# A change to a kernel

A Trainium2 kernel in Tile. Each change is traced through the code before it is run; then its result is given, and at the end why.

## The inputs

From the reference program:

~~~python
kernel_name = 'mk_gnn_resnorm_d1_gnn_r8_36cd62'
_drawn_inputs = setup_inputs
def setup_inputs(seed: int=0):
    np.random.seed(seed)
    _w = jnp.asarray
    def _rec_inputs():
        import jax
        import jax.numpy as jnp
        _gk = jax.random.key(seed)
        x = -0.000202 + 1 * jax.random.normal(jax.random.fold_in(_gk, 1), (12500, 128), jnp.float32)
        _s = jax.random.randint(jax.random.fold_in(_gk, 2), (100000,), 0, 12500, jnp.int32)
        _d = jax.random.randint(jax.random.fold_in(_gk, 3), (100000,), 0, 12500, jnp.int32)
        _loop = jnp.arange(12500, dtype=jnp.int32)
        src = jnp.concatenate([_s, _d, _loop])
        dst = jnp.concatenate([_d, _s, _loop])
        _o = jnp.argsort(dst, stable=True)
        src = src[_o]
        dst = dst[_o]
        edge_attr_128 = -4.21973e-05 + 0.999841 * jax.random.normal(jax.random.fold_in(_gk, 11), (212500, 128), jnp.float32)
        return (x, src, dst, edge_attr_128)
    x, src, dst, edge_attr_128 = _rec_inputs()
    def _L0_gnn_setup():
        import jax, jax.numpy as jnp
        import numpy as np
        NUM_HEADS = 8
        BN_EPS = 1e-05
        ATTN_EPS = 1e-06
        key = jax.random.key(seed)
        N, E, D = (6250, 75000, 128)
        ks = jax.random.split(key, 7)
        s = 1.0 / np.sqrt(D).astype(np.float32)
        return {'x': jax.random.normal(ks[0], (N, D), jnp.float32), 'edge_attr': jax.random.normal(ks[1], (E, D), jnp.float32), 'WQ': jax.random.normal(ks[2], (D, D), jnp.float32) * s, 'WK': jax.random.normal(ks[3], (D, D), jnp.float32) * s, 'WV': jax.random.normal(ks[4], (D, D), jnp.float32) * s, 'WE': jax.random.normal(ks[5], (D, D), jnp.float32) * s, 'bn_gamma': jnp.ones((D,), jnp.float32), 'bn_beta': jnp.zeros((D,), jnp.float32), 'edge_index': jax.random.randint(ks[6], (2, E), 0, N, dtype=jnp.int32)}
    _L0_gnn_all = _L0_gnn_setup()
    _L0_gnn_in = {k: v for k, v in _L0_gnn_all.items() if k in ('WQ', 'WK', 'WV', 'WE', 'bn_gamma', 'bn_beta')}
    del _L0_gnn_all
    return {'x': x, 'src': src, 'dst': dst, 'edge_attr_128': edge_attr_128, 'L0_gnn_WQ': _L0_gnn_in['WQ'], 'L0_gnn_WK': _L0_gnn_in['WK'], 'L0_gnn_WV': _L0_gnn_in['WV'], 'L0_gnn_WE': _L0_gnn_in['WE'], 'L0_gnn_bn_gamma': _L0_gnn_in['bn_gamma'], 'L0_gnn_bn_beta': _L0_gnn_in['bn_beta']}
def setup_inputs(seed=0):
    import zlib
    import numpy as np
    out = dict(_drawn_inputs(seed))
    spreads = {'L0_gnn_bn_gamma': (1.0, 0.2), 'L0_gnn_bn_beta': (0.0, 0.1)}
    factors = {}
    for name, (base, spread) in spreads.items():
        noise = np.random.default_rng([zlib.crc32(name.encode()), seed]).standard_normal(out[name].shape)
        drawn = base * np.exp(spread * noise) if base else spread * noise
        out[name] = jnp.asarray(drawn.astype(out[name].dtype))
    for name, factor in factors.items():
        out[name] = (out[name] * factor).astype(out[name].dtype)
    return out
~~~

## The kernel

This version passes the check below.

~~~python
from contextlib import ExitStack
import concourse.bass as bass
import concourse.tile as tile
from concourse import mybir
from concourse.bass import ds
from concourse._compat import with_exitstack
F32 = mybir.dt.float32
BF16 = mybir.dt.bfloat16
U8 = mybir.dt.uint8
I32 = mybir.dt.int32
AF = mybir.ActivationFunctionType
OP = mybir.AluOpType
AX = mybir.AxisListType
ET = mybir.EngineType
P = 128
H = 8
DH = 16
W = P + H
G = 8
U = 4
WN = 64
CH = 512
NSLOT = 8
NX = 8
EARLY = 4
RUN = 64
FIRST_ROW = 8
ROW_LAG = 3
ROW_STREAMS = (("SP", 16), ("ACT", 12))
RQ = 4
LAST = [3, 2]
def plan(N, T):
    n, r = divmod(T - sum(LAST), U)
    sizes = [U] * n + [r] * (r > 0) + list(LAST)
    assert n > 1 and len(sizes) % 2 == 0
    starts = [sum(sizes[:g]) for g in range(len(sizes))]
    cuts = list(range(0, N - 64, CH)) + [N - 64, N]
    due = {}
    thr = [0.0] * len(sizes)
    for j, c in enumerate(cuts[1:]):
        need = (c + (64 if c < N - CH else 24)) * T
        g = next((g for g, t in enumerate(starts) if t * N >= need), None)
        if g is not None:
            due.setdefault(g, []).append(j)
            thr[g] = float(c)
    return sizes, starts, cuts, due, thr
def row_plan(sizes):
    full = sizes.count(U) // 2
    used, plan_ = set(), []
    for _, n in ROW_STREAMS:
        groups, end = [], 0
        while True:
            end += P
            g = FIRST_ROW + -(-end // n) - 1 + ROW_LAG
            while g in used:
                g += 1
            if g >= full:
                break
            used.add(g)
            groups.append(g)
        plan_.append(groups)
    return plan_
def row_table(sp, sizes, starts):
    import numpy as np
    out = []
    for (_, n), groups in zip(ROW_STREAMS, row_plan(sizes)):
        ids = np.concatenate([sp[:, starts[2 * g] + G - 1] for g in groups])
        blocks = -(-len(ids) // (P * n))
        pad = np.zeros((blocks * P * n,), np.int32)
        pad[:len(ids)] = ids
        out.append(pad.reshape(blocks, P, n).transpose(1, 0, 2).reshape(P, blocks * n))
    return np.ascontiguousarray(np.concatenate(out, axis=1))
@with_exitstack
def gnn_kernel(
    ctx: ExitStack,
    tc: tile.TileContext,
    x: bass.AP,
    xT: bass.AP,
    src: bass.AP,
    rsrc: bass.AP,
    dst: bass.AP,
    dstb: bass.AP,
    eaT: bass.AP,
    wq: bass.AP,
    wk: bass.AP,
    wv: bass.AP,
    we: bass.AP,
    gamma: bass.AP,
    beta: bass.AP,
    thr: bass.AP,
    out: bass.AP,
    slow_only: bool = False,
):
    nc = tc.nc
    N, D = out.shape
    T = src.shape[1]
    NW = dstb.shape[1]
    usizes, ustarts, cuts, due, _ = plan(N, T)
    NG = NW // 2
    sizes = [usizes[2 * g] + usizes[2 * g + 1] for g in range(NG)]
    starts = [ustarts[2 * g] for g in range(NG)]
    NCH = len(cuts) - 1
    assert D == P and NW == len(usizes)
    ctx.enter_context(tc.manual_schedule())
    consts = ctx.enter_context(tc.tile_pool(name="consts", bufs=1))
    dram = ctx.enter_context(tc.tile_pool(name="dram", bufs=1, space=bass.MemoryType.DRAM))
    rows = ctx.enter_context(tc.tile_pool(name="rows", bufs=1))
    lps = ExitStack()
    pps = ExitStack()
    psp = pps.enter_context(tc.tile_pool(name="psum", bufs=1, space=bass.MemoryType.PSUM))
    wp = lps.enter_context(tc.tile_pool(name="work", bufs=2))
    tps = ExitStack()
    tab = tps.enter_context(tc.tile_pool(name="table", bufs=1))
    late = []
    kvd = dram.tile([N, 2 * P], F32, name="kvd")
    relT = dram.tile([T, P], BF16, name="relT")
    small_ps = psp.tile([P, 4, P], F32, name="ps_m", bufs=1)
    sum_ps = psp.tile([P, 4 * P], F32, name="ps_a", bufs=1)
    iota_ps, spare_ps = small_ps[:, 2, :], sum_ps[:, W:W + P]
    def exp_ps(g):
        c = (g % 2) * G * H
        return small_ps[:, 3, c:c + G * H].rearrange("p (t h) -> p t h", h=H)
    nxg = min(NX, sum(k == G for k in sizes))
    srcs = consts.tile([P, T], I32, name="srcs")
    nc.scalar.dma_start(srcs[:, :nxg * G], src[:, :nxg * G])
    w_kv = consts.tile([P, 2 * P], F32, name="w_kv")
    nc.sync.dma_start(w_kv[:, :P], wk)
    nc.sync.dma_start(w_kv[:, P:], wv)
    hx = consts.tile([P, N + P], F32, name="hx")
    cut = RUN * U
    loaded = [0]
    def load_xT(upto):
        while loaded[0] < min(upto, N):
            c = loaded[0]
            n = min(512 if c < 1024 else 1024, N - c)
            nc.sync.dma_start(hx[:, c:c + n], xT[:, c:c + n])
            loaded[0] += n
    load_xT(1024)
    base_i = consts.tile([P, NW], I32, name="base_i")
    rel_i = consts.tile([P, T], I32, name="rel_i")
    rel = rel_i.bitcast(F32)
    w_q = consts.tile([P, P], F32, name="w_q")
    w_e = consts.tile([P, P], F32, name="w_e")
    gb = consts.tile([P, 2], F32, name="gb")
    def load_rest():
        nc.scalar.dma_start(base_i, bass.AP(tensor=dstb.tensor, offset=dstb.offset, ap=[[0, P], [1, NW]]))
        nc.scalar.dma_start(rel_i[:, :cut], dst[:, :cut])
        nc.scalar.dma_start(row_ids, rsrc)
        nc.scalar.dma_start(w_q, wq)
        nc.scalar.dma_start(w_e, we)
        nc.scalar.dma_start(srcs[:, nxg * G:cut], src[:, nxg * G:cut])
    def load_last():
        nc.scalar.dma_start(rel_i[:, cut:], dst[:, cut:])
        nc.scalar.dma_start(srcs[:, cut:], src[:, cut:])
        nc.scalar.dma_start(gb[:, 0:1], gamma)
        nc.scalar.dma_start(gb[:, 1:2], beta)
    io_i = wp.tile([P, 4, P], I32, name="xt", bufs=2)[:, 0, :]
    nc.gpsimd.iota(io_i, pattern=[[1, P]], base=0, channel_multiplier=0)
    pi_i = consts.tile([P, 1], I32, name="pi_i")
    nc.gpsimd.iota(pi_i, pattern=[[0, 1]], base=0, channel_multiplier=1)
    nc.vector.tensor_copy(iota_ps, io_i)
    piota = consts.tile([P, 1], F32, name="piota")
    nc.vector.tensor_copy(piota, pi_i)
    ident = consts.tile([P, P], F32, name="ident")
    nc.vector.tensor_scalar(ident, iota_ps, piota, None, op0=OP.is_equal)
    wiota = consts.tile([P, 1], F32, name="wiota")
    nc.vector.tensor_copy(wiota[:WN], piota[:WN])
    nc.vector.tensor_scalar(wiota[WN:], piota[WN:], float(-WN), None, op0=OP.add)
    cent = consts.tile([P, P], F32, name="cent")
    nc.vector.tensor_scalar(cent, ident, -1.0 / P, None, op0=OP.add)
    ones = consts.tile([P, 1], F32, name="ones")
    nc.vector.memset(ones, 1.0)
    ones_row = consts.tile([1, P], F32, name="ones_row")
    nc.vector.memset(ones_row, 1.0)
    eps = consts.tile([P, 1], F32, name="eps")
    nc.vector.memset(eps, 1e-5)
    nc.vector.memset(hx[:, N:], 0.0)
    stats = consts.tile([P, NCH, 6], F32, name="stats")
    KV, XG, SLOT, PAIR = {}, {}, {}, {}
    free = list(range(NSLOT))
    pending = list(range(nxg, NG))
    table = [False]
    steady = [False]
    def slot(i):
        return rows.tile([P, 2 * G * P], F32, name=f"slot{i}")
    def kv_view(g, t):
        SLOT[g] = t[0]
        v = t[1].rearrange("p (g d) -> p g d", d=2 * P)
        KV[g] = lambda a, b, c, n=P: (v[:, a:b, c:c + n] if g not in by_row or b < G else
                                      by_row[g][:, :, c:c + n])
    def gather(out, table, e):
        return nc.gpsimd.indirect_dma_start(out=out, out_offset=None, in_=table,
                                            in_offset=bass.IndirectOffsetOnAxis(ap=srcs[:, e:e + 1], axis=0))
    queued = []
    def issue(n=0):
        while len(queued) > n:
            f, *a = queued.pop(0)
            f(*a)
    def pace(step):
        if queued:
            f, *a = queued.pop(0)
            tc.add_manual_dep(f(*a).ins, step.ins.name,
                              mybir.DependencyInfo(mybir.DependencyClass.Sync, mybir.DependencyReason.DATA),
                              reason="pace")
    by_row, fill = {}, {}
    cols = 0
    for (by, n), groups in zip(ROW_STREAMS, row_plan(usizes)):
        tot = len(groups) * P
        for q in range(-(-tot // n)):
            at = (q % P, cols + q // P * n, min(n, tot - q * n))
            fill[by, FIRST_ROW + q] = at + (groups, q * n)
        cols += -(-tot // (P * n)) * n
        by_row.update({g: None for g in groups})
    row_ids = consts.tile([P, cols], I32, name="row_ids")
    kvb = kvd.bitcast(U8).rearrange("n d -> (n d)")
    def parts(g, a, b):
        return [(a, b - 1), (b - 1, b)] if g in by_row and b == G else [(a, b)]
    def fetch_rows(by, g):
        if (by, g) not in fill:
            return
        p, c, n, groups, at = fill[by, g]
        engine, eng = (ET.SP, nc.sync) if by == "SP" else (ET.Activation, nc.scalar)
        _, offs = nc.values_load_multi_w_load_instructions(
            row_ids[p:p + 1, c:c + n], engines=(engine,), min_val=0, max_val=(N - 1) * 8 * P,
            skip_runtime_bounds_check_because="node ids")
        for r, off in enumerate(offs, at):
            k = groups[r // P]
            if r % P == 0:
                by_row[k] = late[0].tile([P, 1, 2 * P], F32, name="byrow_" + by, bufs=2)
            eng.dma_start(by_row[k][r % P:r % P + 1, 0, :].bitcast(U8), kvb[ds(off, 8 * P)].unsqueeze(0))
    def load_kv():
        while free and pending and table[0]:
            g = pending.pop(0)
            i = free.pop(0)
            kv_view(g, (i, slot(i)))
            for j in range(sizes[g] - (g in by_row)):
                queued.append((gather, KV[g](j, j + 1, 0, 2 * P).rearrange("p a d -> p (a d)"), kvd,
                               starts[g] + j))
            if not steady[0]:
                issue()
    for g in range(nxg):
        if g % 2 == 0:
            PAIR[g // 2] = free.pop(0)
            t = slot(PAIR[g // 2])
        XG[g] = t[:, (g % 2) * G * P:(g % 2 + 1) * G * P].rearrange("p (g d) -> p g d", d=P)
        for j in range(G):
            queued.append((gather, XG[g][:, j, :], x, g * G + j))
    for _ in range(11):
        f, *a = queued.pop(0)
        f(*a)
    turn = [0]
    def evac(o, i, act=None):
        turn[0] += 1
        if act or (act is None and turn[0] % 2):
            return nc.scalar.activation(o, i, AF.Copy)
        return nc.vector.tensor_copy(o, i)
    def wide():
        t = psp.tile([P, 4, P], F32, name=("ps_e", "ps_q")[turn[0] % 2], bufs=2)
        return t.rearrange("p (a b) d -> p a (b d)", b=2)
    def turned():
        return psp.tile([P, 4, P], F32, name="ps_t", bufs=2)
    XT = {}
    def turn_x(g, a, act=None):
        XT[g, a] = wp.tile([P, 4, P], F32, name="xt", bufs=2)
        ps = turned()
        for j in range(4):
            nc.tensor.transpose(ps[:, j, :], XG[g][:, a + j, :], ident)
        evac(XT[g, a], ps, act)
    def project(g, a, ps_kv, act=None):
        for c in (0, 2):
            ps = ps_kv()
            for j in (0, 1):
                nc.tensor.matmul(ps[:, j, :], XT[g, a][:, c + j, :], w_kv, start=True, stop=True)
            evac(KV[g](a + c, a + c + 2, 0, 2 * P), ps, act)
        if a and (g % 2 or g == nxg - 1):
            free.append(PAIR[g // 2])
            load_kv()
    def within(f, g):
        return f(g) if 0 <= g < NG else None
    runs = []
    for w, k in enumerate(usizes):
        if runs and runs[-1][2] == k and runs[-1][1] - runs[-1][0] < RUN:
            runs[-1][1] = w + 1
        else:
            runs.append([w, w + 1, k])
    def vw(a, r):
        return a[:, ustarts[r[0]]:ustarts[r[0]] + (r[1] - r[0]) * r[2]].rearrange("p (g k) -> p g k", k=r[2])
    def bc(a, r):
        return a[:, r[0]:r[1], None].to_broadcast([P, r[1] - r[0], r[2]])
    base_f = consts.tile([P, NW], F32, name="base_f")
    lim = consts.tile([P, NW], F32, name="lim")
    keep = consts.tile([P, NG], F32, name="keep")
    carry = consts.tile([P, NG], F32, name="carry")
    def locate():
        nc.vector.tensor_copy(base_f, base_i)
        nc.vector.tensor_sub(lim[:, :NW - 1], base_f[:, 1:], base_f[:, :NW - 1])
        nc.vector.memset(lim[:, NW - 1:], float(P))
        of = lim.rearrange("p (g h) -> p g h", h=2)
        for h in (0, 1):
            r = slice(h * WN, (h + 1) * WN)
            nc.vector.tensor_scalar(keep[r], of[r, :, h], wiota[r], None, op0=OP.is_gt)
            nc.vector.tensor_scalar(carry[r], of[r, :, h], wiota[r], None, op0=OP.is_equal)
        nc.vector.tensor_scalar(lim, lim, WN - 0.5, None, op0=OP.min)
    def place(r):
        nc.vector.tensor_copy(vw(rel, r), vw(rel_i, r))
        nc.vector.tensor_tensor(vw(rel, r), vw(rel, r), bc(base_f, r), op=OP.subtract)
        end = ustarts[r[0]] + (r[1] - r[0]) * r[2]
        for t in range(ustarts[r[0]], end, P):
            n = min(P, end - t)
            ps = spare_ps
            nc.tensor.transpose(ps[:n], rel[:, t:t + n], ident)
            row = wp.tile([P, P], BF16, name="relrow", bufs=2)
            nc.vector.tensor_copy(row[:n], ps[:n])
            nc.scalar.dma_start(relT[t:t + n, :], row[:n])
    RB = {}
    def load_quad(q):
        t = late[0].tile([P, RQ, U * P], BF16, name="rbq", bufs=2)
        for h in (0, 1):
            at = ustarts[2 * RQ * q + h] * P
            nc.sync.dma_start(t[h * WN:(h + 1) * WN], bass.AP(
                tensor=relT.tensor, offset=relT.offset + at, ap=[[0, WN], [G * P, RQ], [1, U * P]]))
        for k in range(RQ):
            RB[RQ * q + k] = t[:, k, :]
    quads = range(-(-2 * FIRST_ROW // RQ), sizes.count(G) // RQ)
    def load_rel(g):
        if g // RQ in quads:
            return
        RB[g] = wp.tile([P, U * P], BF16, name="rb", bufs=3)
        for h in (0, 1):
            t, n = ustarts[2 * g + h], usizes[2 * g + h]
            nc.sync.dma_start(RB[g][h * WN:(h + 1) * WN, :n * P],
                              bass.AP(tensor=relT.tensor, offset=relT.offset + t * P, ap=[[0, WN], [1, n * P]]))
    mv = consts.tile([P, 2], F32, name="mv")
    ab = consts.tile([P, 2], F32, name="ab")
    def norm_factors():
        nc.vector.bn_aggr(mv, stats)
        nc.scalar.activation(ab[:, 0:1], mv[:, 1:2], AF.Sqrt, bias=eps)
        nc.vector.reciprocal(ab[:, 0:1], ab[:, 0:1])
        nc.vector.tensor_mul(ab[:, 0:1], ab[:, 0:1], gb[:, 0:1])
        nc.vector.tensor_mul(ab[:, 1:2], ab[:, 0:1], mv[:, 0:1])
        nc.vector.tensor_sub(ab[:, 1:2], gb[:, 1:2], ab[:, 1:2])
    warm = consts.tile([P, 1], F32, name="warm")
    bad = consts.tile([P, len(runs) + 1], F32, name="bad")
    bad_i = consts.tile([1, 1], I32, name="bad_i")
    def check(i):
        if i < len(runs):
            tmp = wp.tile([P, 4, P], F32, name="xt", bufs=2).rearrange("p a b -> p (a b)")[:, :RUN * U] \
                .rearrange("p (g k) -> p g k", k=U)
            r = runs[i]
            v = tmp[:, :r[1] - r[0], :r[2]]
            nc.vector.tensor_tensor(v, vw(rel, r), bc(lim, r), op=OP.is_gt)
            nc.vector.scalar_tensor_tensor(v, vw(rel, r), 0.0, v, op0=OP.is_lt, op1=OP.add,
                                           accum_out=bad[:, i:i + 1])
        elif i == len(runs):
            t, thr_s = (wp.tile([P, 4, P], F32, name="xt", bufs=2).rearrange("p a b -> p (a b)")[0:1, :NW]
                        for _ in range(2))
            assert NW <= 4 * P
            nc.sync.dma_start(thr_s, thr)
            nc.vector.memset(bad[:, i:], 0.0)
            nc.vector.tensor_tensor(t, base_f[0:1, :], thr_s, op=OP.is_lt)
            nc.vector.tensor_reduce(bad[0:1, i:], t, axis=AX.X, op=OP.add)
        elif i == len(runs) + 1:
            t = wp.tile([P, 1], F32, name="bad1", bufs=1)
            nc.vector.tensor_reduce(t, bad, axis=AX.X, op=OP.add)
            if slow_only:
                nc.vector.memset(t, 1.0)
            ps = spare_ps
            nc.tensor.matmul(ps[0:1, 0:1], t, ones, start=True, stop=True)
            nc.vector.tensor_copy(bad_i, ps[0:1, 0:1])
    B4 = 4 * P
    NY = -(-N // B4)
    XR = {}
    todo = list(range(NY))
    def width(i):
        return min(B4, N - i * B4)
    def load_x():
        t = slot(free.pop(0))
        for k in range(4):
            if todo:
                i = todo.pop(0)
                XR[i] = t[:, k * B4:(k + 1) * B4]
                nc.sync.dma_start(XR[i][:, :width(i)], xT[:, i * B4:i * B4 + width(i)])
    EA, OH, OT, Q3, XW, BASE, MSG, QE, OS, AT, AGG, WT, PW = ({} for _ in range(13))
    def nt(g):
        return sizes[g]
    def halves(g):
        return [(0, usizes[2 * g]), (usizes[2 * g], nt(g))]
    def load(g):
        n = nt(g)
        EA[g] = wp.tile([P, G, P], F32, name="ea", bufs=3)
        nc.sync.dma_start(EA[g][:, :n, :].rearrange("p a b -> p (a b)"),
                          eaT[:, starts[g] * P:(starts[g] + n) * P])
    def project_main(g):
        half = [tab.tile([P, 4, 2 * P], F32, name="t", bufs=4) for _ in range(2)]
        KV[g] = lambda a, b, c, n=P: half[a // 4][:, a % 4:a % 4 + b - a, c:c + n]
        turn_x(g, 0, True)
        turn_x(g, 4, True)
        yield
        for a in (0, 4):
            project(g, a, lambda: turned().rearrange("p (a b) d -> p a (b d)", b=2), True)
            yield
    def q_window(g):
        _, BASE[g] = nc.values_load_multi_w_load_instructions(
            base_i[0:1, 2 * g:2 * g + 2], engines=(ET.Activation,), min_val=0, max_val=N,
            skip_runtime_bounds_check_because="node ids")
        XW[g] = wp.tile([P, P], F32, name="xw", bufs=8)
        for h in (0, 1):
            nc.scalar.activation(XW[g][:, h * WN:(h + 1) * WN], hx[:, ds(BASE[g][h], WN)], AF.Copy)
    def onehot(g):
        n, m = usizes[2 * g], usizes[2 * g + 1]
        t = wp.tile([P, U * P + U * WN], F32, name="oh", bufs=2)
        one = t[:, :n * P].rearrange("p (a b) -> p a b", b=P)
        two = t[:, U * P:U * P + m * WN].rearrange("p (a b) -> p a b", b=WN)
        OH[g] = [one[:, j, :] for j in range(n)] + [two[:, j, :] for j in range(m)]
        r = rel[:, starts[g]:starts[g] + nt(g)]
        nc.vector.tensor_tensor(one, iota_ps[:, None, :].to_broadcast([P, n, P]),
                                r[:, :n, None].to_broadcast([P, n, P]), op=OP.is_equal)
        nc.vector.tensor_scalar(one[:, :, WN], r[:, :n], lim[:, 2 * g:2 * g + 1], None, op0=OP.is_equal)
        nc.vector.tensor_tensor(two, iota_ps[:, None, :WN].to_broadcast([P, m, WN]),
                                r[:, n:, None].to_broadcast([P, m, WN]), op=OP.is_equal)
    def turned_onehot(g):
        OT[g] = wp.tile([P, U * P], BF16, name="ot", bufs=2)
        if usizes[2 * g] == usizes[2 * g + 1] == U:
            nc.vector.tensor_scalar(OT[g], RB[g], wiota, None, op0=OP.is_equal)
        else:
            for h in (0, 1):
                r, m = slice(h * WN, (h + 1) * WN), usizes[2 * g + h] * P
                nc.vector.tensor_scalar(OT[g][r, :m], RB[g][r, :m], wiota[r], None, op0=OP.is_equal)
    PQ, QR = {}, {}
    def q_mm(g):
        PQ[g] = small_ps[:, 0, :]
        return nc.tensor.matmul(PQ[g], XW[g], w_q, start=True, stop=True)
    def q_hi(g):
        Q3[g] = wp.tile([P, 3, P], BF16, name="q3", bufs=2)
        nc.scalar.activation(Q3[g][:, 0, :], PQ[g], AF.Copy, scale=0.25)
    def q_mid(g):
        QR[g] = wp.tile([P, P], F32, name="qr", bufs=1)
        nc.vector.scalar_tensor_tensor(QR[g], PQ[g], 0.25, Q3[g][:, 0, :], op0=OP.mult, op1=OP.subtract)
        nc.scalar.activation(Q3[g][:, 1, :], QR[g], AF.Copy)
    def q_lo(g):
        nc.vector.tensor_sub(Q3[g][:, 2, :], QR[g], Q3[g][:, 1, :])
    def ehqe(g):
        QE[g], WT[g] = [], []
        for a, b in halves(g):
            eh = psp.tile([P, U * P], F32, name="ps_e", bufs=2)[:, :(b - a) * P]
            nc.tensor.matmul(eh, w_e, EA[g][:, a:b, :].rearrange("p a b -> p (a b)"), start=True, stop=True)
            t = wp.tile([P, U * P], F32, name="wt", bufs=2)
            nc.scalar.activation(t[:, :(b - a) * P], eh, AF.Copy)
            WT[g].append(t)
            QE[g].append(psp.tile([P, U * P], F32, name="ps_q", bufs=2)[:, :(b - a) * P])
        for k in range(3):
            for h, (a, b) in enumerate(halves(g)):
                r = slice(h * WN, (h + 1) * WN)
                nc.tensor.matmul(QE[g][h], Q3[g][r, k, :], OT[g][r, :(b - a) * P], start=(k == 0), stop=(k == 2))
    def both(g, h):
        a, b = halves(g)[h]
        t = WT[g][h][:, :(b - a) * P]
        nc.vector.tensor_tensor(t, t, QE[g][h], op=OP.mult)
    def turn_back(g):
        PW[g] = []
        for h, (a, b) in enumerate(halves(g)):
            ps = turned()
            for j in range(b - a):
                nc.tensor.transpose(ps[:, j, :], WT[g][h][:, j * P:(j + 1) * P], ident)
            PW[g].append(ps)
    PR, SS, RZ = {}, {}, {}
    def products(g):
        PR[g] = wp.tile([P, G, P], F32, name="p", bufs=1)
        for i, (a, b) in enumerate(halves(g)):
            for c, d in parts(g, a, b):
                nc.vector.tensor_tensor(PR[g][:, c:d, :], KV[g](c, d, 0), PW[g][i][:, c - a:d - a, :], op=OP.mult)
    def scores(g):
        n = nt(g)
        SS[g] = wp.tile([P, G, H], F32, name="s", bufs=1)
        nc.vector.tensor_reduce(SS[g][:, :n, :], PR[g][:, :n, :].rearrange("p t (h d) -> p t h d", d=DH),
                                axis=AX.X, op=OP.add)
    def clip_exp(g):
        n = nt(g)
        nc.vector.tensor_scalar(SS[g][:, :n, :], SS[g][:, :n, :], 5.0, -5.0, op0=OP.min, op1=OP.max)
        MSG[g] = wp.tile([P, G, W], F32, name="msg", bufs=2)
        nc.scalar.activation(exp_ps(g)[:, :n, :], SS[g][:, :n, :], AF.Exp)
        nc.scalar.activation(MSG[g][:, :n, P:], SS[g][:, :n, :], AF.Exp)
    def message(g):
        for a, b in (halves(g) if g < nxg and g not in SLOT else parts(g, 0, sizes[g])):
            nc.vector.tensor_tensor(
                MSG[g][:, a:b, :P].rearrange("p t (h d) -> p t h d", d=DH),
                KV[g](a, b, P).rearrange("p t (h d) -> p t h d", d=DH),
                exp_ps(g)[:, a:b, :, None].to_broadcast([P, b - a, H, DH]), op=OP.mult)
        if g in SLOT:
            free.append(SLOT[g])
            load_kv()
    def gather_sum(g):
        AGG[g] = sum_ps[:, :W]
        n = usizes[2 * g]
        for j in [*range(n - 1), *range(n, nt(g)), n - 1]:
            if g and j == n - 1:
                nc.tensor.matmul(AGG[g][0:1, :], carry[WN:, g - 1:g], OS[g - 1][WN:], start=False, stop=False)
            nc.tensor.matmul(AGG[g][WN if j >= n else 0:], OH[g][j], MSG[g][:, j, :], start=(j == 0),
                             stop=(j == n - 1))
    def sums_out(g):
        OS[g] = wp.tile([P, W], F32, name="os", bufs=2)
        nc.scalar.activation(OS[g], AGG[g], AF.Copy)
    def denom(g):
        RZ[g] = wp.tile([P, H], F32, name="rz", bufs=2)
        nc.vector.tensor_scalar(RZ[g], OS[g][:, P:], 1e-6, None, op0=OP.add)
    def recip(g):
        nc.vector.reciprocal(RZ[g], RZ[g])
    def attn(g):
        AT[g] = wp.tile([P, P], F32, name="at", bufs=1)
        nc.vector.scalar_tensor_tensor(
            AT[g].rearrange("p (h d) -> p h d", d=DH), OS[g][:, :P].rearrange("p (h d) -> p h d", d=DH),
            keep[:, g:g + 1], RZ[g][:, :, None].to_broadcast([P, H, DH]), op0=OP.mult, op1=OP.mult)
    NEW = {}
    def add_x(g):
        NEW[g] = ps = (psp.tile([P, 4, P], F32, name="ps_t", bufs=2)[:, 0, :] if NG - 3 <= g < NG - 1 else
                       small_ps[:, 1, :])
        nc.tensor.matmul(ps, AT[g], ident, start=True, stop=False)
        return nc.tensor.matmul(ps, ident, XW[g], start=False, stop=True)
    def x_out(g):
        for h in (0, 1):
            nc.scalar.activation(hx[:, ds(BASE[g][h], WN)], NEW[g][:, h * WN:(h + 1) * WN], AF.Copy)
    def bn_part(j):
        nc.vector.bn_stats(stats[:, j, :], hx[:, cuts[j]:cuts[j + 1]])
    NB = -(-N // P)
    def table_rows(b):
        t = tab.tile([P, 4, 2 * P], F32, name="t", bufs=4)
        for q in range(b, min(b + 4, NB), 2):
            ps = wide()
            m = min(2, NB - q)
            for i in range(m):
                n = min(P, N - (q + i) * P)
                nc.tensor.matmul(ps[:n, i, :], hx[:, (q + i) * P:(q + i) * P + n], w_kv, start=True, stop=True)
            fl = min(m, N // P - q)
            if fl:
                step = evac(t[:, q - b:q - b + fl, :], ps[:, :fl, :])
            if fl < m:
                nc.vector.tensor_copy(t[:n, q - b + fl, :], ps[:n, fl, :])
        full = min(4, N // P - b)
        if full > 0:
            nc.sync.dma_start(kvd[b * P:(b + full) * P, :].rearrange("(c p) d -> p c d", p=P), t[:, :full, :])
        if b + 4 > N // P and N % P:
            r0 = N // P * P
            nc.sync.dma_start(kvd[r0:N, :], t[:N - r0, N // P - b, :])
        while len(queued) > max(0, nxg * G - 11 - 11 * (b // 4 + 1) // 5):
            pace(step)
    NQ = -(-NB // 4)
    early = min(EARLY, nxg)
    piece = {}
    for k in range(2 * early):
        piece.setdefault(3 + k * (NQ - 4) // (2 * early), []).append((k // 2, 4 * (k % 2)))
    def both_halves(g):
        both(g, 0)
        both(g, 1)
    steps = [[(locate,)], [(place, runs[0])], [(q_window, 0), (q_window, 1)], [(q_mm, 0), (q_hi, 0)],
             [(q_mid, 0), (load_rel, 0)], [(q_lo, 0), (load, 0)], [(q_mm, 1), (q_hi, 1), (load_rel, 1)],
             [(q_mid, 1), (q_window, 2)], [(q_lo, 1), (load_rel, 2)], [(load, 1)], [(turned_onehot, 0)],
             [(turned_onehot, 1)], [], [(ehqe, 0), (both_halves, 0)], [(turn_back, 0), (q_mm, 2), (q_hi, 2)],
             [(q_mid, 2)]]
    first_step = NQ - len(steps) - 1
    assert first_step > 3 and max(piece) < first_step + 14
    for q in range(NQ):
        load_xT((q + 5) * 4 * P)
        if q == 2:
            load_rest()
        for g, a in piece.get(q, []):
            if a == 0:
                i = free.pop(0)
                kv_view(g, (i, slot(i)))
            turn_x(g, a)
        table_rows(4 * q)
        for g, a in piece.get(q, []):
            project(g, a, wide)
        k = q - first_step
        if 0 <= k < len(steps):
            for f, *a in steps[k]:
                f(*a)
    while queued:
        f, *a = queued.pop(0)
        f(*a)
    table[0] = True
    load_kv()
    ehqe(1)
    onehot(0)
    within(load, 2)
    turned_onehot(2)
    load_rel(3)
    q_window(3)
    load_rel(4)
    load(3)
    done = set()
    first_check, every = NG // 8, max(1, NG // (2 * len(runs) + 4))
    assert first_check + every * (len(runs) + 1) < NG
    steady[0] = True
    def bn_parts(a, b):
        for w in range(a, b):
            for j in due.get(w, []):
                bn_part(j)
                done.add(j)
    AHEAD = [0, 1, 2, 3, 4, 5, 6, 12, 18]
    RING = ["ps_e", "ps_e", "ps_q", "ps_q", "ps_t", "ps_t", "ps_a", "ps_m"]
    def blocks(i):
        n = width(i)
        return [(k, min(P, n - k * P)) for k in range(-(-n // P))]
    def part_of_x(i, ps):
        for k, m in blocks(i):
            nc.tensor.matmul(ps[:m, k, :], XR[i][:, k * P:k * P + m], cent, start=(k == 0), stop=False)
    PX = {}
    def ahead(i):
        if i in AHEAD:
            r = RING[i % len(RING)]
            PX[i] = psp.tile([P, 4, P], F32, name=r, bufs=RING.count(r))
            part_of_x(i, PX[i])
    for g in range(NG):
        within(load, g + 4)
        within(load_rel, g + 5)
        if (g + 6) % RQ == 0 and (g + 6) // RQ in quads:
            load_quad((g + 6) // RQ)
        fetch_rows("SP", g)
        within(products, g)
        if g == NG - 1:
            ahead(2)
            ahead(3)
        within(both_halves, g + 1)
        step = within(add_x, g - 3)
        step = within(q_mm, g + 3) or step
        if step is not None and queued:
            pace(step)
        issue()
        within(gather_sum, g - 1)
        if g + 1 < nxg and g + 1 not in SLOT:
            for _ in project_main(g + 1):
                pass
        if g == NG - 2:
            ahead(0)
            ahead(1)
        within(turn_back, g + 1)
        within(scores, g)
        within(clip_exp, g)
        within(q_hi, g + 3)
        within(x_out, g - 3)
        within(sums_out, g - 1)
        within(q_lo, g + 2)
        within(denom, g - 2)
        within(recip, g - 2)
        within(attn, g - 2)
        within(q_window, g + 4)
        within(turned_onehot, g + 3)
        within(ehqe, g + 2)
        within(q_mid, g + 3)
        fetch_rows("ACT", g)
        if g == NG - 1:
            add_x(g - 2)
        within(message, g)
        within(onehot, g + 1)
        if g == 2:
            load_last()
        for r in runs[1:]:
            if g == max(4, r[0] // 2 - 12):
                place(r)
        if g >= first_check and (g - first_check) % every == 0:
            check((g - first_check) // every)
        while free and todo and not pending:
            load_x()
        if g == NG - 2:
            flag = [nc.values_load(bad_i[0:1, 0:1], min_val=0, max_val=1 << 20,
                                   skip_runtime_bounds_check_because="a count")]
        bn_parts(2 * g - 5, 2 * g - 3)
        if g == 4:
            nc.vector.tensor_scalar(row_ids, row_ids, 8 * P, None, op0=OP.mult)
        if g == FIRST_ROW - 1:
            tps.close()
            late.append(tps.enter_context(tc.tile_pool(name="late", bufs=1)))
    last = NG - 1
    nc.scalar.activation(warm, eps, AF.Sqrt)
    gather_sum(last)
    x_out(last - 2)
    denom(last - 1)
    recip(last - 1)
    attn(last - 1)
    add_x(last - 1)
    sums_out(last)
    x_out(last - 1)
    denom(last)
    recip(last)
    attn(last)
    bn_parts(2 * last - 3, 2 * last + 1)
    add_x(last)
    for i in (4, 5, 6):
        ahead(i)
    x_out(last)
    for j in range(NCH):
        if j not in done:
            bn_part(j)
    norm_factors()
    tps.close()
    lps.close()
    pairs = [[i] for i in range(min(2, NY))] + [list(range(i, min(i + 2, NY))) for i in range(2, NY - 1, 2)]
    if pairs[-1][-1] < NY - 1:
        pairs.append([NY - 1])
    if len(pairs[-1]) > 1 and width(NY - 1) < B4:
        pairs[-1:] = [[NY - 2], [NY - 1]]
    on_vector = {i for i in range(8, NY, 2) if width(i) == B4 and i not in AHEAD}
    by_reduce = {0, 2} | {i for i in range(3, NY, 2) if width(i) == B4}
    def last_stage(fin, bank, PX):
        Y, PY, V = {}, {}, {}
        pick = fin.tile([P, P], BF16, name="pick", bufs=1)
        nc.gpsimd.memset(pick, 0.0)
        for r in (0, 32, 64):
            nc.gpsimd.memset(pick[r:r + 1], 1.0)
        shift = fin.tile([P, P], BF16, name="shift", bufs=1)
        scaled_cent = fin.tile([P, P], F32, name="scaled_cent", bufs=1)
        def residual(i):
            c, n = i * B4, width(i)
            if i in AHEAD:
                return
            Y[i] = fin.tile([P, B4], F32, name="y", bufs=8)
            y, h = Y[i][:, :n], hx[:, c:c + n]
            if i in on_vector:
                nc.vector.scalar_tensor_tensor(y, h, ab[:, 0:1], XR[i][:, :n], op0=OP.mult, op1=OP.add)
            else:
                nc.gpsimd.tensor_scalar(y, h, ab[:, 0:1], ab[:, 1:2], op0=OP.mult, op1=OP.add)
                nc.gpsimd.tensor_tensor(y, y, XR[i][:, :n], op=OP.add)
        def split_shift():
            ps = bank(7)[:65, 0, :]
            nc.tensor.matmul(ps, ab[:, 1:2].to_broadcast([P, 65]), cent, start=True, stop=True)
            rest = fin.tile([P, P], F32, name="rest", bufs=1)
            mid = fin.tile([P, P], BF16, name="mid", bufs=1)
            nc.scalar.activation(shift[:65], ps, AF.Copy)
            nc.vector.tensor_sub(rest[:65], ps, shift[:65])
            nc.scalar.activation(mid[:65], rest[:65], AF.Copy)
            nc.scalar.activation(shift[32:33], mid[32:33], AF.Copy)
            nc.vector.tensor_sub(shift[64:65], rest[64:65], mid[64:65])
        def centred(i):
            PY[i] = ps = PX[i] if i in PX else bank(i)
            c, full = i * B4, i in AHEAD
            if i == 0:
                split_shift()
            if full:
                if i not in PX:
                    part_of_x(i, ps)
                for k, m in blocks(i):
                    nc.tensor.matmul(ps[:m, k, :], hx[:, c + k * P:c + k * P + m], scaled_cent, start=False,
                                     stop=False)
            if i < 2:
                nc.tensor.matmul(ps, ab[:, 1:2].to_broadcast([P, P]), cent[:, None, :].to_broadcast([P, 4, P]),
                                 start=False, stop=True)
            elif full or i in on_vector:
                nc.tensor.matmul(ps, pick[:65], shift[:65, None, :].to_broadcast([65, 4, P]), start=not full,
                                 stop=full)
            if not full:
                whole = i in on_vector
                for k, m in blocks(i):
                    nc.tensor.matmul(ps[:m, k, :], Y[i][:, k * P:k * P + m], cent, start=not whole,
                                     stop=(k == 3 or not whole))
        def spread(p):
            nb = len(blocks(p[-1]))
            return V[p[0]][:, :len(p), :nb, 0]
        def variance(p):
            v = fin.tile([P, 2, 4, 1], F32, name="v", bufs=4)
            V[p[0]] = v
            if blocks(p[-1])[-1][1] < P:
                nc.vector.memset(v, 1.0)
            for h, i in sorted(enumerate(p), key=lambda e: e[1] not in by_reduce):
                if i in by_reduce:
                    sq4 = fin.tile([P, 4, P], F32, name="sq4", bufs=2)
                    nc.scalar.activation(sq4, PY[i], AF.Square, scale=P ** -0.5)
                    nc.vector.tensor_reduce(v[:, h, :, 0], sq4, axis=AX.X, op=OP.add)
                else:
                    sq = fin.tile([P, P], F32, name="sq")
                    for k, m in blocks(i):
                        nc.scalar.activation(sq[:m], PY[i][:m, k, :], AF.Square, scale=P ** -0.5,
                                             accum_out=v[:m, h, k, :])
            nc.scalar.activation(spread(p), spread(p), AF.Sqrt, bias=eps)
        def scaled(p):
            v = V[p[0]]
            nc.vector.reciprocal(spread(p), spread(p))
            o = fin.tile([P, 2, 4, P], F32, name="o")
            for h, i in enumerate(p):
                bl = blocks(i)
                c, fb = i * B4, sum(m == P for _, m in bl)
                if fb:
                    nc.vector.tensor_tensor(o[:, h, :fb, :], PY[i][:, :fb, :],
                                            v[:, h, :fb, :].to_broadcast([P, fb, P]), op=OP.mult)
                    nc.sync.dma_start(out[c:c + fb * P, :].rearrange("(c p) d -> p c d", p=P), o[:, h, :fb, :])
                for k, m in bl[fb:]:
                    nc.vector.tensor_scalar(o[:m, h, k, :], PY[i][:m, k, :], v[:m, h, k, :], None, op0=OP.mult)
                    nc.sync.dma_start(out[c + k * P:c + k * P + m, :], o[:m, h, k, :])
        nc.vector.tensor_scalar(scaled_cent, cent, ab[:, 0:1], None, op0=OP.mult)
        for i in range(len(pairs) + 5):
            for f, k in ((residual, i), (centred, i - 2), (variance, i - 2), (scaled, i - 3)):
                if 0 <= k < len(pairs):
                    if f in (residual, centred):
                        for c in pairs[k]:
                            f(c)
                    else:
                        f(pairs[k])
    with tc.tile_pool(name="fin", bufs=3) as fin:
        last_stage(fin, lambda i: psp.tile([P, 4, P], F32, name=RING[i % 8], bufs=RING.count(RING[i % 8])), PX)
    pps.close()
    with tc.If(flag[0] != 0):
        any_order(tc, N, T, hx, xT, src, dst, eaT, w_q, w_e, kvd, dram, ident, stats, cuts)
        norm_factors()
        with tc.tile_pool(name="fin", bufs=3) as fin, \
                tc.tile_pool(name="fps", bufs=8, space=bass.MemoryType.PSUM) as fps:
            last_stage(fin, lambda i: fps.tile([P, 4, P], F32, name="ps_y", bufs=8), {})
def any_order(tc, N, T, hx, xT, src, dst, eaT, w_q, w_e, kvd, dram, ident, stats, cuts):
    nc = tc.nc
    NB = -(-N // P)
    qd = dram.tile([NB * P + P, P], F32, name="qd")
    acc = dram.tile([NB * P + P, W], F32, name="acc")
    with tc.tile_pool(name="ao", bufs=1) as ap, \
            tc.tile_pool(name="ao_ps", bufs=1, space=bass.MemoryType.PSUM) as pp:
        nc.sync.dma_start(hx[:, :N], xT)
        zero = ap.tile([P, W], F32, name="zero")
        nc.vector.memset(zero, 0.0)
        for b in range(NB + 1):
            nc.sync.dma_start(acc[b * P:(b + 1) * P, :], zero)
            qs = ap.tile([P, P], F32, name="qs", bufs=2)
            if b < NB:
                n = min(P, N + P - b * P)
                ps = pp.tile([P, P], F32, name="ps_q", bufs=2)
                nc.tensor.matmul(ps[:n], hx[:, b * P:b * P + n], w_q, start=True, stop=True)
                nc.vector.tensor_copy(qs[:n], ps[:n])
            else:
                nc.vector.memset(qs, 0.0)
            nc.sync.dma_start(qd[b * P:(b + 1) * P, :], qs)
        si = ap.tile([P, 1], I32, name="si")
        di = ap.tile([P, 1], I32, name="di")
        df = ap.tile([P, 1], F32, name="df")
        ea = ap.tile([P, P], F32, name="ea1")
        kv = ap.tile([P, 2 * P], F32, name="kv1")
        qe = ap.tile([P, P], F32, name="qe1")
        ac = ap.tile([P, W], F32, name="ac1")
        sel = ap.tile([P, P], F32, name="sel")
        s = ap.tile([P, H], F32, name="s1")
        msg = ap.tile([P, W], F32, name="msg1")
        with tc.For_i(0, T) as t:
            nc.sync.dma_start(si, src[:, ds(t, 1)])
            nc.sync.dma_start(di, dst[:, ds(t, 1)])
            nc.sync.dma_start(ea, eaT[:, ds(t * P, P)])
            nc.gpsimd.indirect_dma_start(out=kv, out_offset=None, in_=kvd,
                                         in_offset=bass.IndirectOffsetOnAxis(ap=si[:, :1], axis=0))
            nc.gpsimd.indirect_dma_start(out=qe, out_offset=None, in_=qd,
                                         in_offset=bass.IndirectOffsetOnAxis(ap=di[:, :1], axis=0))
            nc.gpsimd.indirect_dma_start(out=ac, out_offset=None, in_=acc,
                                         in_offset=bass.IndirectOffsetOnAxis(ap=di[:, :1], axis=0))
            nc.vector.tensor_copy(df, di)
            dt = pp.tile([P, P], F32, name="ps_d")
            nc.tensor.transpose(dt, df.to_broadcast([P, P]), ident)
            nc.vector.tensor_scalar(sel, dt, df, None, op0=OP.is_equal)
            eh = pp.tile([P, P], F32, name="ps_e1")
            nc.tensor.matmul(eh, ea, w_e, start=True, stop=True)
            nc.vector.scalar_tensor_tensor(qe, qe, 0.25, kv[:, :P], op0=OP.mult, op1=OP.mult)
            nc.vector.tensor_tensor(qe, qe, eh, op=OP.mult)
            nc.vector.tensor_reduce(s, qe.rearrange("p (h d) -> p h d", d=DH), axis=AX.X, op=OP.add)
            nc.vector.tensor_scalar(s, s, 5.0, -5.0, op0=OP.min, op1=OP.max)
            nc.scalar.activation(msg[:, P:], s, AF.Exp)
            nc.vector.tensor_tensor(
                msg[:, :P].rearrange("p (h d) -> p h d", d=DH), kv[:, P:].rearrange("p (h d) -> p h d", d=DH),
                msg[:, P:, None].to_broadcast([P, H, DH]), op=OP.mult)
            sm = pp.tile([P, W], F32, name="ps_s")
            nc.tensor.matmul(sm, sel, msg, start=True, stop=True)
            nc.vector.tensor_add(ac, ac, sm)
            nc.gpsimd.indirect_dma_start(out=acc, out_offset=bass.IndirectOffsetOnAxis(ap=di[:, :1], axis=0),
                                         in_=ac, in_offset=None)
        for b in range(NB):
            n = min(P, N - b * P)
            a = ap.tile([P, W], F32, name="a", bufs=2)
            nc.sync.dma_start(a, acc[b * P:(b + 1) * P, :])
            r = ap.tile([P, H], F32, name="r", bufs=2)
            nc.vector.tensor_scalar(r, a[:, P:], 1e-6, None, op0=OP.add)
            nc.vector.reciprocal(r, r)
            at = ap.tile([P, P], F32, name="at1", bufs=2)
            nc.vector.tensor_tensor(
                at.rearrange("p (h d) -> p h d", d=DH), a[:, :P].rearrange("p (h d) -> p h d", d=DH),
                r[:, :, None].to_broadcast([P, H, DH]), op=OP.mult)
            ps = pp.tile([P, P], F32, name="ps_q", bufs=2)
            nc.tensor.transpose(ps, at, ident)
            nc.vector.tensor_add(hx[:, b * P:b * P + n], hx[:, b * P:b * P + n], ps[:, :n])
        for j in range(len(cuts) - 1):
            nc.vector.bn_stats(stats[:, j, :], hx[:, cuts[j]:cuts[j + 1]])
def lay_out(x, src, dst, edge_attr_128, L0_gnn_WQ, L0_gnn_WK, L0_gnn_WV, L0_gnn_WE, L0_gnn_bn_gamma,
            L0_gnn_bn_beta):
    import numpy as np
    x, src, dst, ea = (np.asarray(a) for a in (x, src, dst, edge_attr_128))
    N, E = x.shape[0], src.shape[0]
    T = -(-E // P)
    sizes, starts, _, _, thr = plan(N, T)
    def tiles(a, fill):
        p = np.full((T * P,), fill, np.int32)
        p[:E] = a
        return np.ascontiguousarray(p.reshape(T, P).T)
    sp = tiles(src, 0)
    eaT = np.zeros((P, T * P), np.float32)
    eaT[:, :E] = ea.T
    return {
        "x": np.ascontiguousarray(x),
        "xT": np.ascontiguousarray(x.T),
        "src": sp,
        "rsrc": row_table(sp, sizes, starts),
        "dst": tiles(dst, N),
        "dstb": np.ascontiguousarray(dst[None, [t * P for t in starts]]),
        "eaT": eaT,
        "wq": np.asarray(L0_gnn_WQ), "wk": np.asarray(L0_gnn_WK),
        "wv": np.asarray(L0_gnn_WV), "we": np.asarray(L0_gnn_WE),
        "gamma": np.asarray(L0_gnn_bn_gamma).reshape(P, 1),
        "beta": np.asarray(L0_gnn_bn_beta).reshape(P, 1),
        "thr": np.asarray([thr], np.float32),
    }
def kernel(**inputs):
    import numpy as np
    import concourse.bacc as bacc
    from concourse.bass_utils import run_bass_kernel_spmd
    N = np.asarray(inputs["x"]).shape[0]
    arrays = lay_out(**inputs)
    nc = bacc.Bacc("TRN2", target_bir_lowering=False, num_devices=1)
    args = [nc.dram_tensor(k, a.shape, mybir.dt.from_np(a.dtype), kind="ExternalInput").ap()
            for k, a in arrays.items()]
    args.append(nc.dram_tensor("out", (N, P), F32, kind="ExternalOutput").ap())
    with tile.TileContext(nc) as tc:
        gnn_kernel(tc, *args)
    r = run_bass_kernel_spmd(nc, [arrays], core_ids=[0])
    return r.results[0]["out"]
~~~

## The check

Each version is built for the chip and then run in the instruction-level simulator with its race detector on. The run must end, and the outputs must be finite and agree with the reference within bounds. A version can fail by a data race, a semaphore race, a deadlock, NaN or inf, wrong values, a read of memory that it has not written, or a refusal by the build. The simulator fills memory that was never written with NaN and refuses most reads of bytes that still belong to an earlier tile. Tile gives a tile its slot at its first write; tiles of one tag take their slots in the order in which the code first writes them, while other ready work may be reordered; a deadlock over slots is found when the kernel is built. The race detector takes semaphore waits and drains, with what follows from them, as order. Queue order serves between TensorE's matmuls and transposes, except in the row-tile case below; on another engine it does not order a compute instruction's write after an earlier compute instruction's read, whatever the distance. It also counts as data races, when nothing orders them, two engines on one PSUM bank and 32-partition quadrant, reads included; two matmuls from different row tiles of one tiling mode into one bank and quadrant; and two Pool instructions in which different Q7 cores both read or both write the same 16 partitions, the cores being counted from each operand's start partition. A wait on an engine's compute instruction covers its earlier compute instructions. Most reads of SBUF or PSUM bytes last written under another tensor's name are refused, padding included.

## Change 1, to the kernel above

~~~diff
--- before.py
+++ after.py
@@ -24,6 +24,7 @@
 NX = 8
 EARLY = 4
 RUN = 64
+ROWS = P
 FIRST_ROW = 8
 ROW_LAG = 3
 ROW_STREAMS = (("SP", 16), ("ACT", 12))
@@ -60,16 +61,8 @@
             groups.append(g)
         plan_.append(groups)
     return plan_
-def row_table(sp, sizes, starts):
-    import numpy as np
-    out = []
-    for (_, n), groups in zip(ROW_STREAMS, row_plan(sizes)):
-        ids = np.concatenate([sp[:, starts[2 * g] + G - 1] for g in groups])
-        blocks = -(-len(ids) // (P * n))
-        pad = np.zeros((blocks * P * n,), np.int32)
-        pad[:len(ids)] = ids
-        out.append(pad.reshape(blocks, P, n).transpose(1, 0, 2).reshape(P, blocks * n))
-    return np.ascontiguousarray(np.concatenate(out, axis=1))
+def row_groups(sizes):
+    return [2 * g for groups in row_plan(sizes) for g in groups]
 @with_exitstack
 def gnn_kernel(
     ctx: ExitStack,
@@ -145,7 +138,9 @@
     def load_rest():
         nc.scalar.dma_start(base_i, bass.AP(tensor=dstb.tensor, offset=dstb.offset, ap=[[0, P], [1, NW]]))
         nc.scalar.dma_start(rel_i[:, :cut], dst[:, :cut])
-        nc.scalar.dma_start(row_ids, rsrc)
+        for q, m, c, n, at in row_loads:
+            nc.scalar.dma_start(row_ids[q % P:q % P + m, c:c + n], bass.AP(
+                tensor=rsrc.tensor, offset=rsrc.offset + at, ap=[[n, m], [1, n]]))
         nc.scalar.dma_start(w_q, wq)
         nc.scalar.dma_start(w_e, we)
         nc.scalar.dma_start(srcs[:, nxg * G:cut], src[:, nxg * G:cut])
@@ -203,15 +198,23 @@
                               mybir.DependencyInfo(mybir.DependencyClass.Sync, mybir.DependencyReason.DATA),
                               reason="pace")
     by_row, fill = {}, {}
-    cols = 0
+    row_loads = []
+    cols = ids = 0
     for (by, n), groups in zip(ROW_STREAMS, row_plan(usizes)):
         tot = len(groups) * P
         for q in range(-(-tot // n)):
             at = (q % P, cols + q // P * n, min(n, tot - q * n))
             fill[by, FIRST_ROW + q] = at + (groups, q * n)
+        for q in range(0, tot // n, P):
+            row_loads.append((q, min(P, tot // n - q), cols + q // P * n, n, ids + q * n))
+        if tot % n:
+            q = tot // n
+            row_loads.append((q, 1, cols + q // P * n, tot % n, ids + q * n))
         cols += -(-tot // (P * n)) * n
+        ids += tot
         by_row.update({g: None for g in groups})
     row_ids = consts.tile([P, cols], I32, name="row_ids")
+    nc.vector.memset(row_ids, 0)
     kvb = kvd.bitcast(U8).rearrange("n d -> (n d)")
     def parts(g, a, b):
         return [(a, b - 1), (b - 1, b)] if g in by_row and b == G else [(a, b)]
@@ -891,13 +894,14 @@
         p[:E] = a
         return np.ascontiguousarray(p.reshape(T, P).T)
     sp = tiles(src, 0)
+    rsrc = [sp[:, starts[g] + G - 1].reshape(P // ROWS, ROWS) for g in row_groups(sizes)]
     eaT = np.zeros((P, T * P), np.float32)
     eaT[:, :E] = ea.T
     return {
         "x": np.ascontiguousarray(x),
         "xT": np.ascontiguousarray(x.T),
         "src": sp,
-        "rsrc": row_table(sp, sizes, starts),
+        "rsrc": np.ascontiguousarray(np.concatenate(rsrc, axis=1)),
         "dst": tiles(dst, N),
         "dstb": np.ascontiguousarray(dst[None, [t * P for t in starts]]),
         "eaT": eaT,
~~~

### Trace

1. The diff, hunk by hunk.
- `ROWS = P`: a host constant, 128.
- `row_table` goes; `row_groups` returns `2 * g` for the groups of both streams in order.
- `load_rest`: the one DMA into `row_ids` becomes a loop over `row_loads`, on the ACT queue, with a hand-built DRAM pattern `[[n, m], [1, n]]`.
- The planning loop gains `row_loads` and the running offset `ids`. After the tile `row_ids` (pool `consts`, `[P, cols]` I32) comes `nc.vector.memset(row_ids, 0)`.
- `lay_out`: `rsrc` becomes a flat row of ids without padding.
No PSUM bank, pool tag or hand-written semaphore is touched.

2. Sizes. E = 212500; T = ceil(212500/128) = 1661 (128·1660 = 212480). `divmod(1656, 4)` = (414, 0), so `sizes` = 414 fours, then 3, 2: 416 units, NG = 208. In `row_plan`, `full` = 207.

3. Group counts. SP, n = 16: after k steps `end` = 128k, g = 8 + 8k − 1 + 3 = 10 + 8k: 18, 26, …, 202 for k = 24; k = 25 gives 210 ≥ 207. So 24 groups, tot = 3072 = 192·16, no remainder.
ACT, n = 12: g = 10 + ceil(128k/12): k = 1 → 21, k = 2 → 32, k = 3 → 42, which SP uses (10 + 32), so 43. k = 18 → 10 + 192 = 202, used, so 203; k = 19 → 10 + 203 = 213, break. So 18 groups, tot = 2304 = 192·12, no remainder. The `if tot % n` branch emits nothing for these inputs.

4. `row_loads` by hand.
SP, cols = 0, ids = 0: q = 0 → (0, 128, 0, 16, 0); q = 128 → (128, 64, 16, 16, 2048). Then cols += ceil(3072/2048)·16 = 32, ids = 3072.
ACT: q = 0 → (0, 128, 32, 12, 3072); q = 128 → (128, 64, 44, 12, 3072 + 1536 = 4608). Then cols += ceil(2304/1536)·12 = 24, total 56; ids = 5376.
Four DMAs. Destinations: `row_ids[0:128, 0:16]`, `[0:64, 16:32]`, `[0:128, 32:44]`, `[0:64, 44:56]`. They are disjoint, and all lie within 56 columns.

5. Is the source in bounds? `rsrc` is a list of 42 arrays, each `sp[:, …]` of 128 entries reshaped to (1, 128); concatenated on axis 1 this gives (1, 5376). The last load reads from 4608 through 4608 + 63·12 + 11 = 5375, the final element. The second SP load ends at 2048 + 63·16 + 15 = 3071, just before the ACT ids. Rows of n elements stepping by n do not overlap.

6. Is the content what `row_table` gave? The old code took `sp[:, starts[2 * g] + G - 1]`; the new takes `starts[g]` with g already doubled by `row_groups`, the same column. Largest: 2·203 = 406, start 1624, column 1631 < 1661. The old layout `pad.reshape(blocks, P, n).transpose(1, 0, 2)` put id number (b·128 + p)·n + j at partition p, column base + b·n + j. The new load with q = 128b puts element `at + p·n + j` = ids + (128b + p)·n + j at partition p, column `cols + b·n + j`. These coincide. Sample: ACT, q = 130 in `fill`: partition 2, columns 44:56, `at` = 1560; the load places element 4608 + 24 = 4632 = 3072 + 1560 there. The order of `row_groups` (SP groups, then ACT groups) matches the order in which `ids` advances.

7. Are the offsets in the right unit? The pattern has the form of the `base_i` load, `offset=dstb.offset`, and of `relT.offset + at` with steps `[G * P, RQ]`, where offsets and steps count elements. The Trainium skill, page "SBUF — State Buffer", states that an access pattern's offsets and steps count elements. `at` is an element count. Shapes agree: `[m, n]` on both sides, I32 on both, so no cast, which the ACT queue could not do. Descriptors number at most 128 per DMA, far under the limit.

8. Who writes the bytes that no load covers? Partitions 64:128 of columns 16:32 and 44:56 were the zero padding of the old table. They are read at `g == 4` by `nc.vector.tensor_scalar(row_ids, row_ids, 8 * P, None, op0=OP.mult)`, which spans the whole tile. Without a writer this would be an unwritten read. `nc.vector.memset(row_ids, 0)` writes the whole tile under the name `row_ids`, with the old padding value. The multiply gives 0 there, and 12499·1024 = 12798976 < 2^24 for real ids, so it stays exact.

9. Is the memset ordered before the loads? In trace order the memset comes right after the tile is created; `load_rest()` is called later, at `q == 2` of the table loop. `row_loads` and `row_ids` are both bound by then. The memset on VectorE and the DMAs from the ACT queue overlap in bytes, a write after write on one tile, outside any `tile_critical`; Tile records such dependencies from the tile's access history and emits the wait. A memset traced after the loads would have wiped the ids; the printed order is the reverse. The four DMAs need no order among themselves, by step 4.

10. Could the new wait close a cycle? The memset's VectorE predecessors in trace order are `nc.vector.memset(hx[:, N:], 0.0)` and the constant setup, which depend only on the two iotas. The memset has no input, and `row_ids` owns its tag in a `bufs=1` pool, so no slot release is awaited. Its successor is a `tensor_copy` in `evac` on other tiles. The ACT queue at `q == 2` waits on an instruction at the head of VectorE's stream, which is no cycle. The operand is SBUF, I32, 128 partitions from partition 0, legal for VectorE.

11. Readers. The multiply at `g == 4` now depends on four DMAs and the memset in place of one DMA; each is a tracked write to the tile. The removed DMA took only its own completion wait with it. `fetch_rows` reads `row_ids[p:p + 1, c:c + n]` from g = 8 on: first trip partition 0, columns 0:16; last SP trip q = 191, partition 63, columns 16:32, loaded by the second DMA; last ACT trip partition 63, columns 44:56. Every register load lands on loaded ids. `cols` is 56 as before, so SBUF use is the same.

12. Weighing. No fault was found: layout, bounds and values reproduce the old table. The riskiest new access is the whole-tile multiply over the padding no longer loaded, closed by `nc.vector.memset(row_ids, 0)`; next is the memset against the four loads, closed by trace order on a tracked tile. The version is expected to pass.

Verdict before the run: it passes the check (chance of passing: 92 in 100).

### Result

The version passed the check. It also gave the right result on a Trainium2 chip.

## Why change 1 passed

A near version read memory that it had not written, or went out of bounds:

~~~text
RuntimeError: Attempt to read data for sbuf tensor row_ids_113 (id: 24) accessed memory that's partially uninitialized
~~~

From that version to this one:

~~~diff
--- before.py
+++ after.py
@@ -215,4 +215,5 @@
         by_row.update({g: None for g in groups})
     row_ids = consts.tile([P, cols], I32, name="row_ids")
+    nc.vector.memset(row_ids, 0)
     kvb = kvd.bitcast(U8).rearrange("n d -> (n d)")
     def parts(g, a, b):
~~~

The change drops the host-side zero padding of `row_table` and loads only real ids. Each stream has 192 rows (3072/16 and 2304/12), so the four `row_loads` fill `row_ids[0:128, 0:16]`, `[0:64, 16:32]`, `[0:128, 32:44]` and `[0:64, 44:56]`. Partitions 64:128 of columns 16:32 and 44:56, which is 64·16 + 64·12 = 1792 elements, get no DMA. Yet at `g == 4` the line `nc.vector.tensor_scalar(row_ids, row_ids, 8 * P, None, op0=OP.mult)` reads the whole tile.

The deciding rule comes from the message: a VectorE read of a tensor region that is partly unwritten is refused. `nc.vector.memset(row_ids, 0)` writes every byte under that name, and it is traced before `load_rest()` is called at `q == 2`, so the ids land on top of the zeros.

The near version lacks only that line, and its run stopped on `row_ids_113` as "partially uninitialized". The message names the tensor, not the instruction; the multiply is the likely reader, since the register loads in `fetch_rows` touch only loaded rows. In the original kernel the same multiply was protected by `nc.scalar.dma_start(row_ids, rsrc)`, which filled the padded table whole. The near version on a chip: not run. The changed version gave the right result there.

The trace in hindsight. The forecast was right. Step 8 decided it: it found the unloaded partitions 64:128 of columns 16:32 and 44:56, the whole-tile multiply that reads them, and the memset that covers them. The near version's message confirms that risk. Steps 4 to 6 closed the layout and bounds, and the counts hold: 24 and 18 groups, `cols` 56, last element 5375. Step 9 rested on Tile emitting the wait between the memset and the four loads, which no printed line shows; the pass under the race detector settles that for this build.

To carry over. When a padded whole-tile load is replaced by loads of only the real data, list the regions no load covers and check every reader that still spans the whole tile. Such a reader on VectorE, unless it is narrowed to the loaded regions, needs a write to those bytes under the tile's name, traced before the reader, and before the partial loads if the write also covers bytes that they load.
